# A change to a kernel

A Trainium2 kernel in raw Bass. Each change is traced through the code before it is run; then its result is given, and at the end why.

## The inputs

From the reference program:

~~~python
kernel_name = 'mk_flamingo_gated_d2_seqx_r4_ec4d10'
~~~

The reference program's inputs, by name, type and shape:

~~~text
x: float32 [4, 1024, 256]
ctx_1024: float32 [4, 77, 256]
mask_BxSxS2_bk0: bool [4, 1024, 77]
mask_1x1xSxS2_bk0: bool [1, 1, 1024, 77]
g_xattn: float32 [2]
g_ffn: float32 [2]
L0_xattn_Wq: float32 [256, 256]
L0_xattn_Wk: float32 [256, 256]
L0_xattn_Wv: float32 [256, 256]
L0_ffn_A: float32 [6, 100, 16]
L0_ffn_B: float32 [6, 16, 256]
L0_ffn_w_gate: float32 [256, 6]
L0_ffn_wt_w: float32 [256, 256]
L0_ffn_wt_b: float32 [256]
L0_ffn_wd_w: float32 [256, 256]
L0_ffn_wd_b: float32 [256]
L0_ffn_scale: float32 [1]
L1_xattn_Wv: float32 [16, 16]
L1_xattn_Wk: float32 [16, 16]
L1_xattn_Wq: float32 [16, 16]
L1_xattn_Wo: float32 [256, 256]
L1_xattn_bo: float32 [256]
L1_ffn_g_info: float32 [12, 2, 256]
L1_ffn_W_qkv: float32 [256, 768]
L1_ffn_W_proj: float32 [256, 256]
L1_ffn_b_proj: float32 [256]
~~~

## The kernel

This version passes the check below. Parts that the changes do not touch are left out, as marked.

~~~python
from contextlib import ExitStack
import numpy as np
import concourse.bass as bass
from concourse import mybir
F32 = mybir.dt.float32
BF16 = mybir.dt.bfloat16
U8 = mybir.dt.uint8
ALU = mybir.AluOpType
ACT = mybir.ActivationFunctionType
AX = mybir.AxisListType.X
B, S, C = 4, 1024, 256
KX = 77
H, D = 16, 16
E, L, R = 6, 100, 16
REG = 5
P = 128
T = B * S
NT = T // P
NC = T // 512
TB = S // P
UNITS = B * 4
# ... lines 22 to 26 left out
NEG_ROW, POS_ROW, MAX_ROW = 96, 97, 98
def build_program(nc, ins, out):
    ctx = ExitStack()
    with ctx:
        def sb(name, shape, dt=F32):
            return ctx.enter_context(nc.sbuf_tensor(name, shape, dt))
        def sem(name):
            return ctx.enter_context(nc.semaphore(name))
        X = sb("X", [P, NT, C])
        R1 = sb("R1", [P, 8192])
        R2 = sb("R2", [P, 8192])
        R3 = sb("R3", [P, 8192])
        R4 = sb("R4", [P, 4096])
        XNT = R1[:, :].rearrange("p (j t) -> p j t", j=2)
        XN = sb("XN", [P, 2, 4, C])
        stats = sb("stats", [P, NT, 6])
        mv = sb("mv", [P, NT, 2])
        rstd = sb("rstd", [P, NT])
        mhalf = sb("mhalf", [P, NT])
# ... lines 46 to 52 stand in the diff
        W = sb("W", [P, 4608])
        at = [0]
        def w(n):
            at[0] += n
            assert at[0] <= 4608
            return W[:, at[0] - n:at[0]]
        def w2(n):
            return w(2 * n).rearrange("p (j n) -> p j n", j=2)
# ... lines 61 to 73 left out
        BW = sb("BW", [P, C])
        BWt = sb("BWt", [P, 2, 97])
        wo1 = sb("wo1", [P, 2, C])
        wproj = sb("wproj", [P, 2, C])
        bo1 = sb("bo1", [P, C])
        bp2 = sb("bp2", [P, C])
        w16 = sb("w16", [P, 3, 16])
        bd = sb("bd", [P, 3, P])
        blk = sb("blk", [P, 8])
        R2f = R2[:, :]
# ... lines 84 to 88 left out
        s_const = sem("constants_made")
        s_gt = sem("gates_tanh")
        s_ks = sem("setup_product")
        s_ksc = sem("setup_copied")
        s_st = sem("stats_done")
        s_ag = sem("aggregated")
        s_rs = sem("rstd_done")
        s_xn = sem("chunk_normalised")
# ... lines 97 to 102 stand in the diff
        V0 = R2f[0:KX, 1232:2256].rearrange("p (b n) -> p b n", b=B)
        P0 = R2f[0:KX, 2256:6352].rearrange("p (b n) -> p b n", b=B)
        V0s = R2f[0:KX, 6352:7376].rearrange("p (b n) -> p b n", b=B)
        M0 = R3f[0:KX, 0:1024].bitcast(U8).rearrange("p (b n) -> p b n", b=B)
        masked = R3f[0:KX, 1024:1025]
        mx0 = small[0:KX, 0:4]
        nb0 = small[0:KX, 4:8]
        den0 = small[0:KX, 8:12]
        rd0 = small[0:KX, 12:16]
        graw = small[:, 16:20]
# ... lines 113 to 122 left out
        OHT = R4[0:98, 0:2048].bitcast(BF16)
# ... lines 124 to 128 left out
        zfix = R4[:, 2048:4096].rearrange("p (u n) -> p u n", u=2)
        gmx = small[:, 32:64]
        eq6 = small[:, 64:256].rearrange("p (i e) -> p i e", e=E)
        gm2 = small[:, 256:288]
        wtie = small[:, 288:294]
        amx = small[:, 296:328].rearrange("p (i o) -> p i o", o=1)
        asum = small[:, 328:360].rearrange("p (i o) -> p i o", o=1)
        arec = small[:, 360:392].rearrange("p (i o) -> p i o", o=1)
        fscale = small[:, 392:393]
# ... lines 138 to 175 left out
        k1T = R5[:, 0:616].rearrange("p (j n) -> p j n", j=2)
        kr1 = R5[:, 616:1232].rearrange("p (j n) -> p j n", j=2)
        kpart = R5[:, 1232:2156].bitcast(BF16).rearrange("p (a j n) -> p a j n", a=3, j=2)
        P1 = R3f[0:KX, 0:4096].rearrange("p (u j n) -> p u j n", u=2, j=4)
        PB = R3f[:, 4096:7168].bitcast(BF16).rearrange("p (u a j n) -> p u a j n", u=2, a=3, j=2)
        xres = R4[:, 2048:4096].rearrange("p (u j n) -> p u j n", u=2, j=2)
        Xs = [v.bitcast(BF16).rearrange("p (j n) -> p j n", j=4)
              for v in (R4[0:SR1, 0:2048], R5[0:SR1, 0:2048], R5[0:SR1, 2048:4096])]
        On = R1[:, :].rearrange("p (i c) -> p i c", i=NT)
        OnT = R3f[:, 0:2048].rearrange("p (u j n) -> p u j n", u=2, j=2)
        M1 = small[:, 400:464].rearrange("p (u q j) -> p u q j", u=2, q=8)
        Mn = small[:, 464:528].rearrange("p (u q j) -> p u q j", u=2, q=8)
        rc1 = small[:, 528:544].rearrange("p (q j) -> p q j", q=4)
# ... lines 189 to 229 left out
        for m in range(2 * UNITS):
# ... lines 231 to 235 left out
        QP = nc.dram_tensor("q_parts", (3, B * C, S), BF16).ap()
        KP = nc.dram_tensor("k_parts", (3, B * C, S), BF16).ap()
        MR = nc.dram_tensor("max_rows", (2, 16, P), BF16).ap()
        CR = nc.dram_tensor("class_rows", (4, B, 4, S), BF16).ap()
        KT = R2[:, :].rearrange("p (j t) -> p j t", j=2)
        V2 = R3[:, :].rearrange("p (u k n) -> p u k n", u=UNITS, k=TB)
        On2 = R1[:, :].rearrange("p (k u n) -> p k (u n)", u=UNITS, k=TB)
        PB2 = R5[:, 0:3072].bitcast(BF16).rearrange("p (u a j n) -> p u a j n", u=2, a=3, j=2)
# ... lines 244 to 254 stand in the diff
        Oe2 = XNf[:, 0:1024].rearrange("p (u n) -> p u n", u=2)
        mro = XNf[0:16, 1024:1152].bitcast(BF16).rearrange("p (u n) -> p u n", u=2)
        crow = XNf[0:1, 0:2048].bitcast(BF16)
        Pn = W[:, 0:1024]
        PnT = W[:, 1024:2048].rearrange("p (k n) -> p k n", k=TB)
        Qbd = W[:, 2048:2560].rearrange("p (b j n) -> p b j n", b=B, j=2)
# ... lines 261 to 267 stand in the diff
        blk32 = sm2[:, 840:872]
        qgb = sm2[:, 872:936].rearrange("p (j g) -> p j g", j=2)
        sums = W[:, 3840:4352]
        BBm = sm2[:, 24:152]
        Rfull = sm2[:, 152:192].rearrange("p (g r) -> p g r", g=8)
        Rsel = sm2[:, 192:197]
        rmask = sm2[:, 200:208]
        regm = sm2[:, 208:240]
        QR = sm2[:, 240:280].rearrange("p (j b r) -> p j b r", j=2, b=B)
        simc = sm2[:, 280:312]
        cls = sm2[:, 312:440].rearrange("p (k i) -> p k i", k=4)
        tmp32 = sm2[:, 440:472]
        mm2 = sm2[:, 472:474]
        mmr = sm2[0:2, 474:475]
        mmd = sm2[0:2, 476:478]
        ones2 = sm2[0:2, 480:608]
        mmb = sm2[:, 608:610]
        rng = sm2[:, 610:611]
        rrg = sm2[:, 611:612]
        clsT = sm2[:, 612:676].bitcast(BF16)
        onesb = sm2[0:1, 676:708].bitcast(BF16)
        rmx = sm2[:, 708:712]
        rnm = sm2[:, 712:716]
        rden = sm2[:, 716:720]
        rrd = sm2[:, 720:724]
        MX = sm2[:, 728:760].rearrange("p (u q j) -> p u q j", u=2, q=4)
        rc2 = sm2[:, 792:808].rearrange("p (q j) -> p q j", q=4)
        simr = sm2[:, 808:840]
# ... lines 296 to 301 left out
        s_xb2 = sem("bias2_added")
# ... lines 303 to 328 left out
        s_clw2 = sem("register_key_row_written")
        s_crl = sem("register_key_row_loaded")
        s_rq = sem("register_scores")
        s_rm = sem("register_chain")
        s_rex = sem("register_probs")
        s_rpt = sem("register_probs_transposed")
        s_rpc = sem("register_probs_copied")
        s_rv = sem("register_values")
# ... lines 337 to 343 stand in the diff
        s_turn = sem("turn_filled")
        s_tfree = sem("turn_free")
        s_sco = sem("scores2")
        s_sfree = sem("score_bank_free")
        s_pv2 = sem("values2_product")
        s_oe2 = sem("out2_copied")
        s_vst = sem("values_staged")
        s_vpre = sem("value_stage_preset")
        s_rc2 = sem("out2_recip")
        s_avg = sem("registers_averaged")
        s_out = sem("output_written")
# ... lines 355 to 360 stand in the diff
            for a in left[:n]:
                PROLOGUE.append(("tile", a))
                if a == 15:
                    PROLOGUE.append(("rows", 0))
            del left[:n]
        add_tiles(2)
        for b in range(B):
            if b + 1 < B:
                PROLOGUE.append(("register scores", b + 1))
            add_tiles(2)
            PROLOGUE.append(("register transposes", b))
            add_tiles(2)
            PROLOGUE.append(("register values", b))
            add_tiles(1)
            PROLOGUE.append(("register sum", b))
# ... lines 376 to 381 stand in the diff
        PLAN[19].append(("rows", 0))
        PLAN[18].append(("out", 0))
        PLAN_LAST = [[] for _ in range(32)] + [[("out", 1)]]
        PLAN_LAST[1].append(("rows", 1))
        PLAN_LAST[18].append(("out", 0))
        TURNS0 = 33
        TURNS = sum(len(x) for x in PLAN)
        flat, flat_last = sum(PLAN, []), sum(PLAN_LAST, [])
        ROWS1, ROWS0, ROWS1_LAST = flat.index(("rows", 1)), flat.index(("rows", 0)), flat_last.index(("rows", 1))
# ... lines 391 to 393 left out
        def _(sp):
            def load_x(b):
                sp.dma_start(X[:, TB * b:TB * b + TB, :],
                             ins["x"][b].rearrange("(i p) c -> p i c", p=P)).then_inc(s_x[b], 16)
            load_x(0)
            for dst, src in ((ctxT, ins["ctxT"]), (wk0, ins["wk0T"]), (wq0, ins["wq0"]), (wv0, ins["wv0T"])):
                sp.dma_start(dst, src.rearrange("(j p) n -> p j n", p=P)).then_inc(s_w0, 16)
# ... lines 401 to 404 left out
            for i, n in enumerate(("g_xattn", "g_ffn")):
                sp.dma_start(graw[:, 2 * i:2 * i + 2],
                             ins[n].rearrange("(a n) -> a n", a=1).to_broadcast([P, 2])).then_inc(s_g, 16)
# ... lines 408 to 417 left out
            sp.dma_start(fscale, ins["scale"].rearrange("(a n) -> a n", a=1).to_broadcast([P, 1])).then_inc(s_wf, 16)
            sp.dma_start(wo1[:, :, :], ins["wo1T"].rearrange("(j p) n -> p j n", p=P)).then_inc(s_w1, 16)
            sp.dma_start(wproj[:, :, :], ins["wproj"].rearrange("(j p) n -> p j n", p=P)).then_inc(s_w1, 16)
            sp.dma_start(bo1[:, :], ins["bo1"].rearrange("(a n) -> a n", a=1).to_broadcast([P, C])).then_inc(s_w1, 16)
            sp.dma_start(bp2[:, :], ins["bproj"].rearrange("(a n) -> a n", a=1).to_broadcast([P, C])).then_inc(s_w1, 16)
            for i, n in enumerate(("wv1T", "wk1T", "wq1")):
# ... lines 424 to 431 left out
            for n, p in enumerate(K_ORDER):
                sp.dma_start(K1s[16 * n:16 * n + 16],
                             KXP[p].rearrange("(h d) n -> d h n", d=D)).then_inc(s_k1s, 16)
# ... lines 435 to 438 left out
            def load_x_stack(u):
# ... lines 440 to 442 left out
                for n, p in enumerate(Q_ORDER):
                    sp.dma_start(Xs[u % 3][16 * n:16 * n + 16],
                                 XP[p, 64 * hg:64 * hg + 64, S * b:S * b + S]
                                 .rearrange("(j d) t -> d j t", d=D)).then_inc(s_xs[u % 3], 16)
            write_parts(0)
            write_parts(1)
            for u in range(UNITS):
# ... lines 450 to 462 left out
            for c in range(NC):
                rows = slice(C * (c // 2), C * (c // 2) + C)
                t = slice(512 * (c % 2), 512 * (c % 2) + 512)
                sp.wait_ge(s_ql, c + 1)
                for a in range(3):
                    sp.dma_start(QP[a, rows, t].rearrange("(j p) n -> p j n", p=P), PB2[:, 0, a]).then_inc(s_qw, 16)
                sp.wait_ge(s_kl, c + 1)
                for a in range(3):
                    sp.dma_start(KP[a, rows, t].rearrange("(j p) n -> p j n", p=P), PB2[:, 1, a]).then_inc(s_kw2, 16)
            CRu = CR.rearrange("k b g t -> k (b g) t")
            def load_parts(u, j):
                for dst, parts, order in ((QST[j], QP, Q_ORDER), (KST[j], KP, K_ORDER)):
                    for n, a in enumerate(order):
                        src = parts[a].rearrange("(u j d) t -> u d j t", u=UNITS, d=D)
                        sp.dma_start(dst[16 * n:16 * n + 16], src[u]).then_inc(s_stk[j], 16)
            def load_class_rows(u, j):
                for dst, k in ((QST[j], 0), (KST[j], 2)):
                    sp.dma_start(dst[NEG_ROW:POS_ROW + 1],
                                 CRu[k:k + 2].rearrange("k u t -> u k t")[u].unsqueeze(1)
                                 .to_broadcast([2, 4, S])).then_inc(s_stk[j], 16)
# ... lines 483 to 492 stand in the diff
                    row = TB * (B * k + b)
                    sp.dma_start(CR[k, b].rearrange("g (i n) -> i g n", n=P),
                                 clsT[row:row + TB].unsqueeze(1).to_broadcast([TB, 4, P])
                                 ).then_inc(s_clw if k != 2 else s_clw2, 16)
                if k == 2:
                    sp.wait_ge(s_clw2, 16 * B)
# ... lines 499 to 532 stand in the diff
                             X[:, 4 * c:4 * c + 4, :]).then_inc(s_out, 16)
            sp.wait_ge(s_out, 16 * NC)
        @block.gpsimd
        def _(pool):
            pool.memset(identF[:, :], 0.0).then_inc(s_const, 1)
            pool.memset(blk[:, :], 1.0).then_inc(s_const, 1)
            pool.memset(mhalf[:, :], -0.5).then_inc(s_const, 1)
            pool.memset(masked, 1e-9 * 16.0).then_inc(s_const, 1)
            pool.wait_ge(s_const, 4)
            pool.affine_select(out=identF[:, :], in_=identF[:, :], compare_op=ALU.not_equal, fill=1.0,
                               base=0, pattern=[[-1, P]], channel_multiplier=1).then_inc(s_const, 1)
            pool.wait_ge(s_const, 5)
            pool.tensor_copy(identB[:, :], identF[:, :]).then_inc(s_const, 1)
            pool.affine_select(out=blk[:, :], in_=blk[:, :], compare_op=ALU.is_ge, fill=0.0,
                               base=0, pattern=[[-16, 8]], channel_multiplier=1).then_inc(s_const, 1)
            pool.wait_ge(s_const, 7)
            pool.affine_select(out=blk[:, :], in_=blk[:, :], compare_op=ALU.is_ge, fill=0.0,
                               base=15, pattern=[[16, 8]], channel_multiplier=-1).then_inc(s_const, 1)
            def ln_rstd(k):
                for b in range(B):
                    v = slice(TB * b, TB * b + TB)
# ... lines 554 to 579 left out
            for b in range(B):
                pool.wait_ge(s_xn, NC * 2 + 2 * b + 2)
                xs = X[:, TB * b:TB * b + TB, :]
                pool.tensor_tensor(xs, xs, bo1[:, :].unsqueeze(1).to_broadcast([P, TB, C]), ALU.add).then_inc(s_xb, 1)
# ... lines 584 to 588 left out
            for q in range(2):
                v = Rfull[64 * q:64 * q + 64]
                pool.affine_select(out=v, in_=v, compare_op=ALU.not_equal, fill=1.0, base=0,
                                   pattern=[[-REG, 8], [-1, REG]], channel_multiplier=1).then_inc(s_c2, 1)
                pool.wait_ge(s_c2, 5 + q)
            for b in range(B):
                pool.memset(regm[0:REG, TB * b:TB * b + 1], 1.0).then_inc(s_c2, 1)
            ln_rstd(3)
            pool.wait_ge(s_qk, 1)
            pool.wait_ge(s_qc, 3)
            pool.tensor_tensor(qgn, qgn, mhalf[:, 0:2], ALU.pow).then_inc(s_qc, 1)
            pool.tensor_scalar(bp2[:, :], bp2[:, :], gates[:, 3:4], None, ALU.mult).then_inc(s_gb2, 1)
            for c in range(NC):
                pool.wait_ge(s_qm, c + 1)
                pool.tensor_tensor(PB2[:, 0, 2], res2[:, 0], PB2[:, 0, 1], ALU.subtract).then_inc(s_ql, 1)
                pool.wait_ge(s_km, c + 1)
# ... lines 605 to 642 stand in the diff
            act.activation(gates[:, :], graw, ACT.Tanh).then_inc(s_gt, 1)
            for n, (dst, i, rows, cols) in enumerate(
                    [(kT0[:, j, :], 4 + j, P, 308) for j in range(2)]
                    + [(KW0[:, j, :], 6 + j, P, 308) for j in range(2)]):
                act.wait_ge(s_ks, n + 1)
                act.copy(dst, bank(i)[0:rows, 0:cols]).then_inc(s_ksc, 1)
            for n in range(2):
                act.wait_ge(s_ks, 5 + n)
# ... lines 651 to 658 left out
            for b in range(B):
                act.wait_ge(s_nb0, 3 * b + 3)
                act.activation(P0[:, b, :], bank(4 + 2 * (b % 2), 2)[0:KX, :], ACT.Exp, bias=nb0[:, b:b + 1],
# ... lines 662 to 679 left out
            for c in range(NC):
                v = attn[:, 4 * c:4 * c + 4, :]
                act.wait_ge(s_ad, c + 1)
                act.activation(v, v, ACT.Exp, scale=C ** -0.5).then_inc(s_ae, 1)
# ... lines 684 to 691 left out
            for c in range(NC):
                act.wait_ge(s_dl, c + 1)
                act.activation(comb[:, 4 * c:4 * c + 4, :],
                               bank(2 * (c % 2), 2).rearrange("p (i n) -> p i n", i=4), ACT.Exp,
# ... lines 696 to 699 left out
            def part_h(n, src):
# ... lines 701 to 704 left out
                act.copy(PB[:, c % 2, 0, n % 2], src).then_inc(s_ph, 1)
# ... lines 706 to 715 left out
            for j in range(2):
                act.copy(V1a[:, :, 8 * j:8 * j + 8, 0:D],
                         bank(4 + j)[0:KX, :].rearrange("p (b h d) -> p b h d", b=B, h=8)).then_inc(s_v1c, 1)
            def max_rows1(m):
# ... lines 720 to 722 left out
                act.copy(Xs[m // 2 % 3][SR:SR1, :, 512 * (m % 2):512 * (m % 2) + 512],
                         bank(2)[SR:SR1, :].unsqueeze(1).to_broadcast([4, 4, 512])).then_inc(s_mrc, 1)
            max_rows1(0)
            max_rows1(1)
            for m in range(2 * UNITS):
# ... lines 728 to 731 left out
                for j in range(4):
                    n = 4 * m + j
                    act.wait_ge(s_sc, n + 1)
                    act.activation(P1[:, m % 2, j, :], bank_of("score", n)[0:KX, :], ACT.Exp,
                                   scale=0.25).then_inc(s_e1, 1)
                if m + 2 < 2 * UNITS:
# ... lines 738 to 778 left out
            for b in range(B):
                act.wait_ge(s_rm, 2 * b + 2)
                if b >= 1:
                    act.wait_ge(s_rpt, b)
                act.activation(Pn, bank(4, 2), ACT.Exp, bias=rnm[:, b:b + 1], scale=0.25,
                               accum_out=rden[:, b:b + 1]).then_inc(s_rex, 1)
                act.wait_ge(s_rpt, b + 1)
                if b >= 1:
# ... lines 787 to 820 stand in the diff
                if c >= 2:
                    act.wait_ge(s_wo, n - 1)
                act.copy(OnT2[:, c % 2], bank(2 * (c % 2), 2).rearrange("p (j t) -> p j t", j=2)).then_inc(s_onc, 1)
        @block.tensor
        def _(pe):
            def keep_warm(i, n):
                for _ in range(n):
                    pe.matmul(bank(i), identB[:, :], identB[:, :].unsqueeze(1).to_broadcast([P, 4, P]),
# ... lines 829 to 860 left out
            def scores0(b):
# ... lines 862 to 866 left out
                for q in range(2):
                    for i in range(2):
                        mm = pe.matmul(bank(4 + 2 * (b % 2) + q)[0:KX, :], KW0[:, i, KX * b:KX * b + KX],
                                       XNT[:, i, S * b + 512 * q:S * b + 512 * q + 512],
# ... lines 871 to 1028 left out
            def scores1(m):
# ... lines 1030 to 1034 left out
                for j in range(4):
                    n = 4 * m + j
                    if u + 1 < UNITS:
                        max_product1(u + 1, (4 * q + j,))
                    o = take_bank("score", n)[0:KX, :]
                    t = slice(512 * q, 512 * q + 512)
# ... lines 1041 to 1062 left out
            for m in range(2 * UNITS):
# ... lines 1064 to 1068 left out
                if m + 2 < 2 * UNITS:
                    max_transposes1(m + 2)
            values1(2 * UNITS - 1)
            out_transposes1(2 * UNITS - 2)
            out_transposes1(2 * UNITS - 1)
# ... lines 1074 to 1081 left out
            pe.wait_ge(s_on, 2 * UNITS)
# ... lines 1083 to 1128 left out
            for c in range(NC):
                t = slice(512 * c, 512 * c + 512)
# ... lines 1131 to 1164 left out
            def register_scores(b):
                if b >= 1:
                    pe.wait_ge(s_rex, b)
                for q in range(2):
                    t = slice(S * b + 512 * q, S * b + 512 * q + 512)
# ... lines 1170 to 1173 left out
                mm.then_inc(s_rq, 1)
            def register_transposes(b):
# ... lines 1176 to 1178 left out
                for k in range(TB):
# ... lines 1180 to 1182 left out
            def register_values(b):
                pe.wait_ge(s_rpc, b + 1)
                for j in range(2):
                    for k in range(TB):
                        mm = pe.matmul(bank(6)[64 * j:64 * j + 64, 0:P], PnT[:, k, 64 * j:64 * j + 64],
                                       V2[:, 4 * b + 2 * j:4 * b + 2 * j + 2, k, :],
                                       start=(k == 0), stop=(k == TB - 1))
                mm.then_inc(s_rv, 1)
            def register_sum(b):
                pe.wait_ge(s_rk, 2 * b + 2)
                pe.matmul(bank(7)[0:REG, 0:C], Rsel, omk.rearrange("p j n -> p (j n)"),
                          start=True, stop=True).then_inc(s_rsm, 1)
            def take_turn(n, k):
                pe.wait_ge(s_tfree, n + 1)
                return bank(2 * (k % 2), 2)
            def max_tile(n, k, a, j):
# ... lines 1199 to 1206 stand in the diff
                pe.transpose(pl[0:16, 0:P], MX[:, half].rearrange("p j q -> p (j q)"), identF[:, :]).then_inc(s_turn, 1)
            def out_turn(n, k, half, seen):
                pl = take_turn(n, k)
                pe.wait_ge(s_oe2, seen)
                for i in range(4):
                    mm = pe.transpose(pl[:, P * i:P * i + P], Oe2[:, half, P * i:P * i + P], identF[:, :])
# ... lines 1213 to 1219 stand in the diff
                    mm = pe.matmul(bank(7)[32 * h:32 * h + 32, :], VST[j][:, k, h, :], PR[:, s % 2, h, :],
                                   start=(k == 0), stop=(k == TB - 1))
# ... lines 1222 to 1234 stand in the diff
                        if what == "tile":
                            max_tile(base + k, k, arg, jn)
                        elif what == "rows":
                            max_rows(base + k, k, arg)
                        else:
                            out_turn(base + k, k, arg, 2 * u + 2 + arg)
# ... lines 1241 to 1247 stand in the diff
                        break
# ... lines 1249 to 1268 stand in the diff
            for what, arg in PROLOGUE:
                if what == "register scores":
                    register_scores(arg)
                elif what == "register transposes":
                    register_transposes(arg)
                elif what == "register values":
                    register_values(arg)
                elif what == "register sum":
# ... lines 1277 to 1289 stand in the diff
                scores2(0, i // 4, i % 4, 0)
                if i < LEAD:
                    max_tile(n + i, n + i + 1, 32 - LEAD + i, 0)
# ... lines 1293 to 1303 stand in the diff
                if c >= 2:
                    pe.wait_ge(s_onc, n - 1)
                for j in range(2):
                    for i in range(4):
                        b, t = c // 2, 4 * (c % 2) + i
                        mm = pe.transpose(bank(2 * (c % 2) + j)[:, P * i:P * i + P],
                                          On2[:, t, C * b + P * j:C * b + P * j + P], identF[:, :])
                mm.then_inc(s_onT, 1)
# ... lines 1312 to 1326 left out
        def _(dve):
            def ln_stats(k, before):
                for b in range(B):
                    before(b)
                    for i in range(TB * b, TB * b + TB):
                        dve.bn_stats(stats[:, i, :], X[:, i, :]).then_inc(s_st, 1)
                    for i in range(TB * b, TB * b + TB):
# ... lines 1334 to 1359 left out
            def maximum0(b):
                sc = bank(4 + 2 * (b % 2), 2)[0:KX, :]
                dve.wait_ge(s_s0, b + 1)
                dve.copy_predicated(sc, M0[:, b, :], masked.to_broadcast([KX, S])).then_inc(s_nb0, 1)
# ... lines 1364 to 1373 left out
            def xattn0_batch(b):
# ... lines 1375 to 1379 left out
                for g in range(4):
                    dve.wait_ge(s_o0, 4 * b + g + 1)
                    xs = X[:, TB * b + 2 * g:TB * b + 2 * g + 2, :]
# ... lines 1383 to 1395 left out
            for i in range(3):
                dve.tensor_tensor(bd[:, i, :].rearrange("p (g d) -> p g d", g=8),
                                  w16[:, i, :].unsqueeze(1).to_broadcast([P, 8, 16]),
                                  blk[:, :].unsqueeze(2).to_broadcast([P, 8, 16]), ALU.mult).then_inc(s_bd, 1)
# ... lines 1400 to 1404 left out
            dve.tensor_tensor(eq6, G, gmx.unsqueeze(2).to_broadcast([P, NT, E]), ALU.is_equal).then_inc(s_gc, 1)
            dve.wait_ge(s_gc, 2)
            dve.tensor_tensor(eq6, eq6, wtie.unsqueeze(1).to_broadcast([P, NT, E]), ALU.mult).then_inc(s_gc, 1)
# ... lines 1408 to 1410 left out
            dve.tensor_tensor(eq6, eq6, gm2.unsqueeze(2).to_broadcast([P, NT, E]), ALU.is_equal).then_inc(s_gc, 1)
            dve.wait_ge(s_gc, 5)
            dve.tensor_copy(OH96[:, :, 0:NB16].rearrange("p i (e r) -> p i e r", e=E),
                            eq6.unsqueeze(3).to_broadcast([P, NT, E, R])).then_inc(s_gc, 1)
            dve.memset(OH96[:, :, NB16:98], 1.0).then_inc(s_gc, 1)
            for c in range(NC):
                dve.wait_ge(s_otc, c + 1)
                v = slice(512 * c, 512 * c + 512)
# ... lines 1419 to 1428 left out
            def attn_norm(c):
                v = slice(4 * c, 4 * c + 4)
# ... lines 1431 to 1435 left out
                dve.tensor_tensor(attn[:, v, :], attn[:, v, :], arec[:, v, :].to_broadcast([P, 4, L]),
                                  ALU.mult).then_inc(s_an, 1)
            for c in range(NC):
                v = slice(4 * c, 4 * c + 4)
# ... lines 1440 to 1443 left out
                dve.tensor_tensor(attn[:, v, :], lg, amx[:, v, :].to_broadcast([P, 4, L]),
# ... lines 1445 to 1448 left out
            for c in range(NC):
                v = slice(512 * c, 512 * c + 512)
# ... lines 1451 to 1475 left out
            def residue(n, src):
# ... lines 1477 to 1480 left out
                dve.tensor_tensor(xres[:, c % 2, n % 2], src, PB[:, c % 2, 0, n % 2],
# ... lines 1482 to 1487 left out
            dve.memset(V1a[:, :, :, D:D + 1], 1.0).then_inc(s_v1m, 1)
            dve.wait_ge(s_m1, 16)
            dve.tensor_scalar(mb1, M1u, -1.0, BIG, ALU.add, ALU.mult).then_inc(s_mk1, 1)
            dve.tensor_copy(I4.rearrange("p (j n) -> p j n", j=4),
                            identB[0:KX, 0:KX].unsqueeze(1).to_broadcast([KX, 4, KX])).then_inc(s_mk1, 1)
            for g in range(4):
                sel = dve.tensor_copy(K1s[SR:SR1, 4 * g:4 * g + 4, :],
                                      identB[SR:SR1, SR:SR1].unsqueeze(2).to_broadcast([4, 4, B * KX]))
# ... lines 1496 to 1504 left out
            def maxima1(m, between=lambda: None):
                u, v = m // 2, slice(4 * (m % 2), 4 * (m % 2) + 4)
# ... lines 1507 to 1513 left out
            def normalise1(m):
# ... lines 1515 to 1520 left out
                dve.reciprocal(rc1, O[:, :, :, D]).then_inc(s_rc, 1)
                dve.wait_ge(s_rc, m + 1)
                dst = On[:, TB * b + 4 * q:TB * b + 4 * q + 4, 64 * hg:64 * hg + 64]
                dve.tensor_tensor(dst.rearrange("p q (j d) -> p q j d", j=4), O[:, :, :, 0:D],
                                  rc1.unsqueeze(3).to_broadcast([P, 4, 4, D]), ALU.mult).then_inc(s_on, 1)
# ... lines 1526 to 1532 left out
            for m in range(2 * UNITS):
                n = half_in(m)
                if m + 2 < 2 * UNITS:
# ... lines 1536 to 1543 left out
            copy_out1(2 * UNITS - 1)
            normalise1(2 * UNITS - 2)
            normalise1(2 * UNITS - 1)
# ... lines 1547 to 1561 left out
            dve.tensor_copy(BBm.rearrange("p (g d) -> p g d", g=8),
                            blk[:, :].unsqueeze(2).to_broadcast([P, 8, 16])).then_inc(s_qc, 1)
# ... lines 1564 to 1571 left out
            def keep_sums(c):
                dve.wait_ge(s_smt, c + 1)
                for kind, dst in enumerate((rn2, dt2)):
# ... lines 1575 to 1643 left out
            for j in range(2):
                dve.tensor_tensor(Qbd[:, :, j, 0:8 * REG].rearrange("p b (g r) -> p b g r", g=8),
                                  QR[:, j].unsqueeze(2).to_broadcast([P, B, 8, REG]),
                                  blk[:, :].unsqueeze(1).unsqueeze(3).to_broadcast([P, B, 8, REG]),
# ... lines 1648 to 1651 left out
            def register_maximum(b):
                dve.wait_ge(s_rq, b + 1)
# ... lines 1654 to 1656 left out
            def register_masked(b):
# ... lines 1658 to 1663 left out
                for j in range(2):
                    v = slice(64 * j, 64 * j + 64)
                    dve.scalar_tensor_tensor(omk[v, j].rearrange("p (g d) -> p g d", g=8),
                                             bank(6)[v, 0:P].rearrange("p (g d) -> p g d", g=8), rrd[v, b:b + 1],
                                             rmask[v].unsqueeze(2).to_broadcast([64, 8, D]), ALU.mult,
# ... lines 1669 to 1682 left out
            def normalise2(n, k, u, half):
# ... lines 1684 to 1686 left out
                dve.reciprocal(rc2, O[:, :, :, D]).then_inc(s_rc2, 1)
                dve.wait_ge(s_rc2, 2 * u + half + 1 + B)
                dst = On2[:, 4 * half:4 * half + 4, bass.ds(64 * u, 64)].rearrange("p q (j d) -> p q j d", j=4)
                dve.tensor_tensor(dst, O[:, :, :, 0:D], rc2.unsqueeze(3).to_broadcast([P, 4, 4, D]),
                                  ALU.mult).then_inc(s_tfree, 1)
            dve.sem_inc(s_tfree, 2)
            n = 0
            for what, arg in PROLOGUE:
# ... lines 1695 to 1698 left out
                elif what == "register sum":
                    register_kept(arg)
                elif what == "tile":
                    reduce_tile(n, n + 1, arg)
                    n += 1
                elif what == "rows":
                    dve.wait_ge(s_rq, B)
                    rows_turn(n, n + 1, arg)
# ... lines 1707 to 1713 stand in the diff
                    for what, arg in step:
                        if what == "tile":
                            reduce_tile(base + k, k, arg)
                        elif what == "rows":
                            rows_turn(base + k, k, arg)
# ... lines 1719 to 1728 stand in the diff
                                     ALU.add).then_inc(s_avg, 1)
            for c in range(NC):
                dve.wait_ge(s_wo, NC + c + 1)
                dve.wait_ge(s_xb2, c // 2 + 1)
                xs = X[:, 4 * c:4 * c + 4, :]
                dve.scalar_tensor_tensor(xs, bank(4 + 2 * (c % 2), 2).rearrange("p (i n) -> p i n", i=4),
                                         gates[:, 3:4], xs, ALU.mult, ALU.add).then_inc(s_x3, 1)
def kernel(**inputs):
# ... lines 1737 to 1776 left out
    out = nc.dram_tensor("out_0", (B, S, C), F32, kind="ExternalOutput").ap()
# ... lines 1778 to 1780 left out
~~~

## The check

Each version is built for the chip and then run in the instruction-level simulator with its race detector on. The run must end, and the outputs must be finite and agree with the reference within bounds. A version can fail by a data race, a semaphore race, a deadlock, NaN or inf, wrong values, a read of memory that it has not written, or a refusal by the build. The simulator fills memory that was never written with NaN and refuses most reads of bytes that still belong to an earlier tile. The race detector takes semaphore waits and drains, with what follows from them, as order. Queue order serves between TensorE's matmuls and transposes, except in the row-tile case below; on another engine it does not order a compute instruction's write after an earlier compute instruction's read, whatever the distance. It also counts as data races, when nothing orders them, two engines on one PSUM bank and 32-partition quadrant, reads included; two matmuls from different row tiles of one tiling mode into one bank and quadrant; and two Pool instructions in which different Q7 cores both read or both write the same 16 partitions, the cores being counted from each operand's start partition. A wait on an engine's compute instruction covers its earlier compute instructions. Most reads of SBUF or PSUM bytes last written under another tensor's name are refused, padding included.

## Change 1, to the kernel above

~~~diff
--- before.py
+++ after.py
@@ -46,7 +46,7 @@
         identF = sb("identF", [P, P])
         identB = sb("identB", [P, P], BF16)
         gates = sb("gates", [P, 4])
-        small = sb("small", [P, 640])
+        small = sb("small", [P, 544])
         ps = ctx.enter_context(nc.psum_tensor("ps", [P, 4096], F32))
         def bank(i, n=1):
             return ps[:, 512 * i:512 * (i + n)]
@@ -97,6 +97,7 @@
         s_tr = sem("chunk_transposed")
         s_xt = sem("chunk_transpose_copied")
         R5 = sb("R5", [P, 4096])
+        KM1 = sb("KM1", [P, 2048], BF16)
         block = ctx.enter_context(nc.Block())
         kT0 = R2f[:, 0:616].rearrange("p (j n) -> p j n", j=2)
         KW0 = R2f[:, 616:1232].rearrange("p (j n) -> p j n", j=2)
@@ -244,11 +245,16 @@
         res2 = XN[:, :, :, :].rearrange("p u i c -> p u (i c)").rearrange("p u (j n) -> p u j n", j=2)
         Qf = R4[:, 0:2048].rearrange("p (u j n) -> p u j n", u=2, j=2)
         Qsq = R4[:, 2048:4096].rearrange("p (u j n) -> p u j n", u=2, j=2)
-        QST = [v.bitcast(BF16).rearrange("p (j n) -> p j n", j=4)
-               for v in (R4[:, 0:2048], R2[:, 0:2048], R2[:, 4096:6144])]
-        KST = [v.bitcast(BF16).rearrange("p (j n) -> p j n", j=4)
-               for v in (R4[:, 2048:4096], R2[:, 2048:4096], R2[:, 6144:8192])]
-        VST = [R5[:, 1024 * n:1024 * n + 1024].rearrange("p (k j d) -> p k j d", k=TB, j=4) for n in range(3)]
+        QST = [v.bitcast(BF16).rearrange("p (j n) -> p j n", j=4) for v in (R2[:, 0:2048], R2[:, 4096:6144])]
+        KST = [v.bitcast(BF16).rearrange("p (j n) -> p j n", j=4) for v in (R2[:, 2048:4096], R2[:, 6144:8192])]
+        VST = [R5[:, 1024 * n:1024 * n + 1024].rearrange("p (k j d) -> p k j d", k=TB, j=4) for n in range(2)]
+        QMH = [[R4[:, 512 * h:512 * h + 512].bitcast(BF16) for h in range(4)],
+               [v[:, 512 * h:512 * h + 512].bitcast(BF16) for v in (R4[:, 3072:4096], R5[:, 2048:3072])
+                for h in range(2)]]
+        QMP = [[R4[:, 1024 * g:1024 * g + 1024].bitcast(BF16) for g in range(2)],
+               [v.bitcast(BF16) for v in (R4[:, 3072:4096], R5[:, 2048:3072])]]
+        KM = [R4[:, 2048:3072].bitcast(BF16).rearrange("p (j n) -> p j n", j=4),
+              KM1[:, :].rearrange("p (j n) -> p j n", j=4)]
         regn = R5[0:REG, 3072:4096].rearrange("p (b c) -> p b c", b=B)
         PR = W[:, 0:4096].rearrange("p (u j n) -> p u j n", u=2, j=4)
         XNf = XN[:, :, :, :].rearrange("p u i c -> p (u i c)")
@@ -261,7 +267,7 @@
         omk = W[:, 2560:2816].rearrange("p (j n) -> p j n", j=2)
         rn2 = W[:, 2816:3328]
         dt2 = W[:, 3328:3840]
-        sm2 = sb("sm2", [P, 1024])
+        sm2 = sb("sm2", [P, 936])
         qgc = sm2[:, 0:2]
         qg2 = sm2[:, 2:4]
         qgn = sm2[:, 4:6]
@@ -337,7 +343,8 @@
         s_rk = sem("register_masked")
         s_rsm = sem("register_summed")
         s_rgn = sem("register_kept")
-        s_stk = [sem(f"stacks_loaded{n}") for n in range(3)]
+        s_stk = [sem(f"stacks_loaded{n}") for n in range(2)]
+        s_mst = [sem(f"max_stacks_loaded{n}") for n in range(2)]
         s_one = sem("max_row_factor_set")
         s_mrw = [sem(f"max_rows_in_dram{n}") for n in range(2)]
         s_row = [sem(f"max_rows_loaded{n}") for n in range(2)]
@@ -355,6 +362,13 @@
         OnT2 = W[:, 0:2048].rearrange("p (u j n) -> p u j n", u=2, j=2)
         SIM_READ, CLS_DONE = 2, 23
         STACK2_DMAS = 14
+        QM_ORDER, KM_ORDER, CLS_ROW, MROWS = (0, 0, 1), (0, 1, 0), 48, 50
+        MSTACK_DMAS = (12 + 3 * 2 + 4 + 2)
+        SCORE_BANKS = [n % 3 for n in range(63)] + [1]
+        def score_bank(n):
+            return bank(4 + SCORE_BANKS[n])
+        def bank_turn(n):
+            return next(d for d in range(1, 8) if SCORE_BANKS[n - d] == SCORE_BANKS[n])
         LEAD = 6
         PROLOGUE, left = [("register scores", 0)], list(range(32 - LEAD))
         def add_tiles(n):
@@ -376,6 +390,7 @@
             add_tiles(1)
         assert not left
         SHIFT = 2
+        SPLIT = False
         ORDER = [(n + SHIFT) % 16 for n in range(16)]
         PLAN = [[("tile", n)] for n in range(32)] + [[("out", 1)]]
         PLAN[1].append(("rows", 1))
@@ -483,10 +498,33 @@
             def load_stacks(u, j):
                 load_parts(u, j)
                 load_class_rows(u, j)
+            def load_max_parts(u, j):
+                for n, a in enumerate(QM_ORDER):
+                    src = QP[a].rearrange("(u g j d) t -> u g d j t", u=UNITS, g=2, d=D)
+                    for t in range(2):
+                        for g in range(2):
+                            sp.dma_start(QMP[j][g][64 * t + 16 * n:64 * t + 16 * n + 16]
+                                         .rearrange("p (j n) -> p j n", j=2), src[u][g]).then_inc(s_mst[j], 16)
+                for n, a in enumerate(KM_ORDER):
+                    src = KP[a].rearrange("(u j d) (h t) -> u h d j t", u=UNITS, d=D, h=2)
+                    for t in range(2):
+                        sp.dma_start(KM[j][64 * t + 16 * n:64 * t + 16 * n + 16], src[u][t]).then_inc(s_mst[j], 16)
+            def load_max_class_rows(u, j):
+                src = CRu.rearrange("k u t -> u k t")[u]
+                for t in range(2):
+                    v = slice(64 * t + CLS_ROW, 64 * t + MROWS)
+                    for g in range(2):
+                        sp.dma_start(QMP[j][g][v].rearrange("p (j n) -> p j n", j=2),
+                                     src[0:2].unsqueeze(1).to_broadcast([2, 2, S])).then_inc(s_mst[j], 16)
+                    sp.dma_start(KM[j][v], src[2:4, 512 * t:512 * t + 512].unsqueeze(1)
+                                 .to_broadcast([2, 4, 512])).then_inc(s_mst[j], 16)
+            def load_max_stacks(u, j):
+                load_max_parts(u, j)
+                load_max_class_rows(u, j)
             sp.wait_ge(s_qw, 48 * NC)
             sp.wait_ge(s_kw2, 48 * NC)
             sp.wait_ge(s_sim, NC)
-            load_parts(0, 0)
+            load_max_parts(0, 0)
             sp.wait_ge(s_sc2, CLS_DONE)
             for k in (2, 0, 1, 3):
                 for b in range(B):
@@ -499,34 +537,37 @@
                     sp.dma_start(crow.rearrange("p (b t) -> p b t", b=B),
                                  CR[2, :, 0, :].unsqueeze(0)).then_inc(s_crl, 16)
             sp.wait_ge(s_clw, 16 * 3 * B)
-            sp.wait_ge(s_one, 1)
-            load_class_rows(0, 0)
+            load_max_class_rows(0, 0)
+            load_max_stacks(1, 1)
             def store_row(j, half, filled, stored):
                 sp.wait_ge(s_tfree, filled)
                 sp.dma_start(MR[half], mro[:, half, :]).then_inc(s_mrw[half], 16)
                 sp.wait_ge(s_mrw[half], 16 * stored + 16)
                 sp.dma_start(QST[j][MAX_ROW:MAX_ROW + 1, :, 512 * half:512 * half + 512],
                              MR[half].rearrange("(h q) n -> h (q n)", h=4).unsqueeze(0)).then_inc(s_row[half], 16)
+            sp.wait_ge(s_rq, B)
+            load_parts(0, 0)
             store_row(0, 0, 2 + 17, 0)
-            sp.wait_ge(s_rq, B)
-            sp.wait_ge(s_one, 3)
-            load_stacks(1, 1)
-            load_stacks(2, 2)
+            sp.wait_ge(s_one, 1)
+            load_class_rows(0, 0)
+            load_parts(1, 1)
+            sp.wait_ge(s_one, 2)
+            load_class_rows(1, 1)
             def body_sp(u, j, last=False, load=True):
                 base = 2 + TURNS0 + TURNS * u + 1
                 store_row(j, 1, base + (ROWS1_LAST if last else ROWS1), u)
+                if load:
+                    load_max_stacks(u + 2, j)
                 if not last:
-                    store_row((j + 1) % 3, 0, base + ROWS0, u + 1)
+                    store_row(1 - j, 0, base + ROWS0, u + 1)
                 if load:
-                    sp.wait_ge(s_pv2, 2 + 16 * (u + 1))
-                    load_stacks(u + 3, j)
-            with sp.Fori(0, 4) as i:
-                for j in range(3):
-                    body_sp(3 * i + j, j)
-            body_sp(12, 0)
-            body_sp(13, 1, load=False)
-            body_sp(14, 2, load=False)
-            body_sp(15, 0, last=True, load=False)
+                    sp.wait_ge(s_sco, 64 * (u + 1))
+                    load_stacks(u + 2, j)
+            with sp.Fori(0, 7) as i:
+                for j in range(2):
+                    body_sp(2 * i + j, j)
+            body_sp(14, 0, load=False)
+            body_sp(15, 1, last=True, load=False)
             for c in range(NC):
                 sp.wait_ge(s_x3, NC + c + 1)
                 sp.dma_start(out[c // 2].rearrange("(i p) c -> p i c", p=P)[:, 4 * (c % 2):4 * (c % 2) + 4, :],
@@ -605,38 +646,33 @@
                 pool.tensor_tensor(PB2[:, 1, 2], res2[:, 1], PB2[:, 1, 1], ALU.subtract).then_inc(s_kl, 1)
             pool.wait_ge(s_kl, NC)
             pool.wait_ge(s_sim, NC)
-            pool.memset(KST[0][NEG_ROW:MAX_ROW + 1], 1.0).then_inc(s_one, 1)
-            pool.wait_ge(s_one, 1)
             pool.wait_ge(s_kw2, 48 * NC)
             pool.wait_ge(s_qw, 48 * NC)
-            for j in range(3):
+            for j in range(2):
                 pool.memset(VST[j], 0.0).then_inc(s_vpre, 1)
-            pool.wait_ge(s_vpre, 3)
-            for j in range(3):
+            pool.wait_ge(s_vpre, 2)
+            for j in range(2):
                 pool.memset(VST[j][:, :, :, D:D + 1], 1.0).then_inc(s_vpre, 1)
             pool.wait_ge(s_vf, NC)
             def stage_values(u, j):
                 pool.tensor_copy(VST[j][:, :, :, 0:D].unsqueeze(1),
                                  V2[:, bass.ds(u, 1)].rearrange("p u k (j d) -> p u k j d", j=4)).then_inc(s_vst, 1)
-            for j in range(3):
+            for j in range(2):
                 stage_values(j, j)
-            pool.wait_ge(s_vst, 3)
+            pool.wait_ge(s_vst, 2)
             pool.wait_ge(s_rq, B)
-            for j in (1, 2):
-                pool.wait_ge(s_one, j)
+            for j in range(2):
                 pool.memset(KST[j][NEG_ROW:MAX_ROW + 1], 1.0).then_inc(s_one, 1)
-            pool.wait_ge(s_one, 3)
+                pool.wait_ge(s_one, j + 1)
             pool.wait_ge(s_gb2, 1)
             pool.wait_ge(s_xn, 4 * NC)
             for b in range(B):
                 xs = X[:, TB * b:TB * b + TB, :]
                 pool.tensor_tensor(xs, xs, bp2[:, :].unsqueeze(1).to_broadcast([P, TB, C]), ALU.add).then_inc(s_xb2, 1)
-            with pool.Fori(0, 4) as i:
-                for j in range(3):
-                    pool.wait_ge(s_pv2, 2 + 16 * (3 * i + j + 1))
-                    stage_values(3 * i + j + 3, j)
-            pool.wait_ge(s_pv2, 2 + 16 * 13)
-            stage_values(15, 0)
+            with pool.Fori(0, 7) as i:
+                for j in range(2):
+                    pool.wait_ge(s_pv2, 2 + 16 * (2 * i + j + 1))
+                    stage_values(2 * i + j + 2, j)
         @block.scalar
         def _(act):
             act.wait_ge(s_g, 32)
@@ -787,34 +823,35 @@
                     act.wait_ge(s_rv, b)
                 act.copy(PnT, bank(6, 2).rearrange("p (k n) -> p k n", k=TB)).then_inc(s_rpc, 1)
             act.wait_ge(s_rv, B)
-            def exps(u, s, j):
+            def exps(u, s):
                 act.wait_ge(s_pv2, 16 * u + s + 1)
                 for h in range(4):
                     n = 4 * s + h
                     act.wait_ge(s_sco, 64 * u + n + 1)
-                    act.activation(PR[:, s % 2, h, :], bank(4 + (64 * j + n) % 3), ACT.Exp,
+                    act.activation(PR[:, s % 2, h, :], score_bank(n), ACT.Exp,
                                    scale=0.25).then_inc(s_sfree, 1)
             def copy_out2(u, half):
                 act.wait_ge(s_pv2, 16 * u + 8 * half + 10)
                 act.copy(Oe2[:, half, :], bank(7)).then_inc(s_oe2, 1)
-            def body_act(u, j, last=False):
+            def body_act(u, last=False):
                 for s in ORDER:
                     if s >= SHIFT:
-                        exps(u, s, j)
+                        exps(u, s)
                     elif not last:
-                        exps(u + 1, s, (j + 1) % 3)
+                        exps(u + 1, s)
                     if s == 8:
                         copy_out2(u, 0)
                     if s == 0:
                         copy_out2(u, 1)
-            act.sem_inc(s_sfree, 3)
+            act.sem_inc(s_sfree, 4)
             act.sem_inc(s_oe2, 1)
             for s in range(SHIFT):
-                exps(0, s, 0)
-            with act.Fori(0, 5) as i:
-                for j in range(3):
-                    body_act(3 * i + j, j)
-            body_act(15, 0, last=True)
+                exps(0, s)
+            with act.Fori(0, 7) as i:
+                for j in range(2):
+                    body_act(2 * i + j)
+            body_act(14)
+            body_act(15, last=True)
             for c in range(NC):
                 n = NC + c
                 act.wait_ge(s_onT, n + 1)
@@ -1199,8 +1236,9 @@
                 pl = take_turn(n, k)
                 q, h = a // 4, a % 4
                 for i in range(2):
-                    mm = pe.matmul(pl[:, 512 * i:512 * i + 512], QST[j][0:MAX_ROW, h, P * q:P * q + P],
-                                   KST[j][0:MAX_ROW, h, 512 * i:512 * i + 512], start=True, stop=True)
+                    v = slice(64 * i, 64 * i + MROWS)
+                    mm = pe.matmul(pl[:, 512 * i:512 * i + 512], QMH[j][h][v, P * q:P * q + P], KM[j][v, h, :],
+                                   start=True, stop=True)
                 mm.then_inc(s_turn, 1)
             def max_rows(n, k, half):
                 pl = take_turn(n, k)
@@ -1213,7 +1251,7 @@
                 mm.then_inc(s_turn, 1)
             def values2(u, s, j):
                 half, k = s // 8, s % 8
-                pe.wait_ge(s_sfree, 3 + 64 * u + 4 * s + 4)
+                pe.wait_ge(s_sfree, 4 + 64 * u + 4 * s + 4)
                 if k == 0:
                     pe.wait_ge(s_oe2, 2 * u + half + 1)
                 for h in range(4):
@@ -1222,13 +1260,13 @@
                 mm.then_inc(s_pv2, 1)
             def scores2(u, s, h, j):
                 n = 4 * s + h
-                pe.wait_ge(s_sfree, 64 * u + n + 1)
-                pe.matmul(bank(4 + (64 * j + n) % 3), KST[j][0:MAX_ROW + 1, h, P * (s % 8):P * (s % 8) + P],
+                pe.wait_ge(s_sfree, 64 * u + n + 5 - bank_turn(n))
+                pe.matmul(score_bank(n), KST[j][0:MAX_ROW + 1, h, P * (s % 8):P * (s % 8) + P],
                           QST[j][0:MAX_ROW + 1, h, 512 * (s // 8):512 * (s // 8) + 512],
                           start=True, stop=True).then_inc(s_sco, 1)
             def body_pe(u, j, loads, last=False):
                 base = TURNS0 + TURNS * u
-                jn = (j + 1) % 3
+                jn = 1 - j
                 k = 0
                 def turns(entries, k):
                     for what, arg in entries:
@@ -1241,7 +1279,8 @@
                         k += 1
                     return k
                 if not last:
-                    pe.wait_ge(s_stk[jn], 16 * STACK2_DMAS * loads)
+                    pe.wait_ge(s_mst[jn], 16 * MSTACK_DMAS * loads)
+                plan = PLAN_LAST if last else PLAN
                 for n, s in enumerate(ORDER):
                     us, js = (u, j) if s >= SHIFT else (u + 1, jn)
                     if s < SHIFT and last:
@@ -1249,20 +1288,24 @@
                     if s == 8:
                         pe.wait_ge(s_row[1], 16 * (u + 1))
                     if s == 0:
+                        pe.wait_ge(s_stk[jn], 16 * STACK2_DMAS * loads)
                         pe.wait_ge(s_row[0], 16 * (u + 2))
                     for h in range(4):
                         scores2(us, s, h, js)
-                        if h % 2 == 1:
-                            k = turns((PLAN_LAST if last else PLAN)[2 * n + h // 2], k)
+                    k = turns(plan[2 * n], k)
+                    if not SPLIT:
+                        k = turns(plan[2 * n + 1], k)
                     if s == 0:
                         values2(u, 15, j)
                     else:
                         if s == 1:
                             pe.wait_ge(s_vst, u + 2)
                         values2(us, s - 1, js)
+                    if SPLIT:
+                        k = turns(plan[2 * n + 1], k)
                 if last:
                     values2(u, 15, j)
-                turns((PLAN_LAST if last else PLAN)[32], k)
+                turns(plan[32], k)
             pe.sem_inc(s_pv2, 2)
             pe.wait_ge(s_qrr, B + 3)
             n = 0
@@ -1277,13 +1320,15 @@
                     register_sum(arg)
                 else:
                     if n == 0:
-                        pe.wait_ge(s_stk[0], 16 * STACK2_DMAS)
+                        pe.wait_ge(s_mst[0], 16 * MSTACK_DMAS)
                     if what == "tile":
                         max_tile(n, n + 1, arg, 0)
                     else:
                         pe.wait_ge(s_tfree, n + 2)
                         max_rows(n, n + 1, arg)
                     n += 1
+            pe.wait_ge(s_one, 2)
+            pe.wait_ge(s_stk[0], 16 * STACK2_DMAS)
             pe.wait_ge(s_row[0], 16)
             pe.wait_ge(s_rgn, B)
             for i in range(4 * SHIFT):
@@ -1293,11 +1338,11 @@
             pe.wait_ge(s_vst, 1)
             for s in range(SHIFT - 1):
                 values2(0, s, 0)
-            pe.wait_ge(s_one, 3)
-            with pe.Fori(0, 5) as i:
-                for j in range(3):
-                    body_pe(3 * i + j, j, i + 1 if j < 2 else i + 2)
-            body_pe(15, 0, 0, last=True)
+            with pe.Fori(0, 7) as i:
+                for j in range(2):
+                    body_pe(2 * i + j, j, i + 1 + j)
+            body_pe(14, 0, 8)
+            body_pe(15, 1, 0, last=True)
             pe.wait_ge(s_avg, 1)
             def transposes2(c):
                 n = NC + c
@@ -1707,7 +1752,7 @@
                     n += 1
             for i in range(LEAD):
                 reduce_tile(n + i, n + i + 1, 32 - LEAD + i)
-            def body_dve(u, j, last=False):
+            def body_dve(u, last=False):
                 base = TURNS0 + TURNS * u
                 k = 0
                 for step in (PLAN_LAST if last else PLAN):
@@ -1719,10 +1764,11 @@
                         else:
                             normalise2(base + k, k, u, arg)
                         k += 1
-            with dve.Fori(0, 5) as i:
-                for j in range(3):
-                    body_dve(3 * i + j, j)
-            body_dve(15, 0, last=True)
+            with dve.Fori(0, 7) as i:
+                for j in range(2):
+                    body_dve(2 * i + j)
+            body_dve(14)
+            body_dve(15, last=True)
             dve.wait_ge(s_tfree, 2 + TURNS0 + TURNS * 15 + 3)
             dve.scalar_tensor_tensor(On2[0:REG, 0, :], On2[0:REG, 0, :], 0.5,
                                      regn.rearrange("p b c -> p (b c)"), ALU.mult,
~~~

### Trace

1. Hunks in order.
 - `small` shrinks 640→544 and `sm2` 1024→936; `KM1` (2048 bf16) is new.
 - QST, KST and VST go from three stacks to two. QST/KST leave R4 for R2; QMH, QMP and KM take R4, R5[2048:3072] and KM1.
 - `s_stk` has two entries and `s_mst` is added.
 - Score banks come from `SCORE_BANKS`, with `bank_turn` in the wait.
 - SP gains max-stack loads and new waits.
 - Pool stages two VSTs and sets two KST one-rows.
 - ACT, PE and DVE loops become 7 x 2 plus units 14 and 15.
 - `max_tile` contracts 50 rows at partitions 0 and 64, and turns run after four scores.

2. Space. X 32768, R1-R3 98304, R4 and R5 32768, XN 8192, W 18432, stats/mv/rstd/mhalf 1280, identF/identB/gates 784, small 2176, BW 1024, BWt 776, wo1/wproj 4096, bo1/bp2 2048, w16 192, bd 1536, blk 32, KM1 4096, sm2 3744. The sum is 212248 bytes against about 208 KiB. That leaves about 600, a little less after padding. Lines 84-88 and others are left out, so a hidden tensor cannot be excluded. The shrunk buffers end exactly at their last printed slices, `rc1` at 544 and `qgb` at 936.

3. Max-stack shapes. `QMP[j][g]` has 2048 bf16 columns seen as (2, 1024); source `"(u g j d) t -> u g d j t"` gives [16, 2, 1024]. `QMH[j][h]` is 1024 columns at 512h words, so h = 2g + j. `KM[j]` is (4, 512), and source half t gives [16, 4, 512] into rows 64t+16n. Rows 0-47 and 64-111 hold parts; 48-49 and 112-113 hold class rows. The matmul reads `slice(64 * i, 64 * i + MROWS)`, rows 0:50 and 64:114, so every row read is written. Orders (0,0,1) and (0,1,0) pair hi·hi, hi·mid and mid·hi. Class pairs CR[0:2] against CR[2:4] match the old stack. Dropped terms only shift the maximum slightly; the same row serves numerator and denominator, so it cancels.

4. Do two row tiles meet in one bank? The matmul i writes `pl[:, 512 * i:...]`, so row tile 0 always takes the even bank and 64 the odd. A later turn in the bank waits `s_tfree`. The `s_turn` increment sits on the second matmul; the Trainium skill's tensor engine page says matmuls complete in program order even across tiles, so the first is covered.

5. DMA counts. Parts: 3·4 + 3·2 = 18; class rows: 4 + 2 = 6; total 24 = MSTACK_DMAS. Full stacks: 12 + 2 = 14. PE wants `loads` = i+1+j: u=0 needs s_mst[1] ≥ 384 (load of unit 1), u=1 needs s_mst[0] ≥ 768 (units 0, 2), u=14 needs s_mst[1] ≥ 3072 (units 1..15 odd, eight loads). s_stk matches: 224, 448, 1792.

6. First writes. R4 held Qf/Qsq and R5[2048:3072] PB2; SP waits s_qw, s_kw2 and s_sim before loading. QST/KST in R2 alias KT, read by `register_scores`; `load_parts(0, 0)` follows `sp.wait_ge(s_rq, B)`, and Pool's KST memset also follows s_rq B. Could that SP wait hang the prologue? Tiles need s_mst[0], whose DMAs precede it. The fourth register score comes before tiles 14, 15 and the rows turn. It closes.

7. Pool cores. `KST[j][NEG_ROW:MAX_ROW + 1]` starts at partition 96, so cores are counted differently from full-height operations. Before the first stands `pool.wait_ge(s_vst, 2)`, between them s_one 1, after them s_one 2. Class-row DMAs wait s_one 1 and 2, and PE waits 2 before scores. VST: zero memsets waited (s_vpre 2), the ones column is disjoint from the copies, and a wait on s_vst covers it.

8. Reloading the max stacks. In body_sp(u), `load_max_stacks(u + 2, j)` follows the store that waited for the rows-1 turn. Index is 2 (tile 0, tile 1, rows 1). The last tiles reading stack j ran in body u-1; the two earlier turns of body u read 1-j. The PE wait on s_mst[j] for unit u is already passed, so no wait sees foreign increments. u=0 follows all 32 prologue tiles.

9. Reloading QST/KST. SP waits `s_sco` ≥ 64(u+1): 64 at u=0, 896 at u=13. Scores are issued with unit u complete before unit u+1, so the count means unit u's last score. PE passed s_stk[j] for unit u at s==0 of body u-1. `store_row(1 - j, 0, ...)` writes row 98 of the other stack after s_sco ≥ 64u, so unit u-1 has stopped reading it. s_row[0] = 16(u+2) and s_row[1] = 16(u+1) match the number of stores. SP reaches the rows-0 store at plan step 19, before PE needs it at step 28.

10. Score banks. The tail is 60→0, 61→1, 62→2, 63→1, then 0→0, 1→1, 2→2. `bank_turn` gives 4 for n=0 (index -4 is 60), 2 for n=1, 4 for n=2, 3 through the middle, 2 for n=63. Exps through g-d done means s_sfree = 4 + g-d+1 = g+5-d, as written. At u=0: waits 1, 4, 3 are met by the initial 4, and n=3 needs 5, the first exp. n=32 needs exp 29. `values2` wants 4+64u+4s+4, all of step s.

11. Can the tighter turn block? Score 63 needs exp 61, which needs s_pv2 16u+16, values2(u,13), issued before step 15. Score 1 of the next unit needs exp 63, available likewise; score 3 needs its exp 0, hence values2(u,14), issued at step 15. No cycle appears. Moving turns after h=3 keeps their order, and DVE follows the same flat plan with 36 turns, even.

12. Values. Pool stages units 0, 1, then u+2 after s_pv2 ≥ 2+16(u+1), the last read of VST[j]; 2+14 = 16 stages. PE's s_vst ≥ u+2 is met by stage u+1. Copy-outs and s_oe2 counts stay 2u+2 and 2u+3. Units 14 and 15 have parities 0 and 1 on PE and SP; ACT and DVE need no parity.

13. Forecast. No fault was met in the printed lines. The riskiest new access is the max-stack reload over R4, R5 and KM1 while PE computes maxima. `store_row`'s `sp.wait_ge(s_tfree, filled)` closes it. Remaining doubt rests on the margin of about 600 bytes and hidden slices of the shrunk buffers. The version should pass.

Verdict before the run: it passes the check (chance of passing: 84 in 100).

### Result

The version passed the check. It also gave the right result on a Trainium2 chip.

## Why change 1 passed

A near version failed with a data race:

~~~text
RaceCondition: Serialization hazard (Pool instruction with Q7 core 0 writing SBUF partitions 96-111 then Pool instruction with Q7 core 6 writing SBUF partitions 96-111): the earlier instruction is Pool instruction #122 and engine Pool is only synchronized with Pool instructions through #120 when the current instruction issues; two Q7 cores both reading, or both writing, the same 16 SBUF partitions at the same time can corrupt data and hang the Pool engine (seen on trn2 hardware). Make the Pool engine wait for the earlier instruction's completion before it issues the current one.
Earlier instruction:
[cut]
~~~

From that version to this one:

~~~diff
--- before.py
+++ after.py
@@ -664,4 +664,5 @@
             for j in range(2):
                 pool.memset(KST[j][NEG_ROW:MAX_ROW + 1], 1.0).then_inc(s_one, 1)
+                pool.wait_ge(s_one, j + 1)
             pool.wait_ge(s_gb2, 1)
             pool.wait_ge(s_xn, 4 * NC)
~~~

The place most easily broken is the pair of `KST` memsets on Pool. `pool.memset(KST[j][NEG_ROW:MAX_ROW + 1], 1.0)` starts at partition 96, and by the check's rule Q7 cores are counted from the operand's start partition. Core 0 therefore writes partitions 96-111. The next Pool compute instruction, `pool.tensor_tensor(xs, xs, ...)` on X, starts at partition 0, so core 6 writes that same group.

`pool.wait_ge(s_one, j + 1)` keeps this right. It waits for 1 after the first memset and for 2 after the second, before the bias additions.

The near version differs only by lacking this wait. Its message says core 0 writes 96-111 in #122, then core 6 writes 96-111, with Pool synchronized only through #120. The likely pair is the second memset and the first bias addition. The waits on `s_gb2` and `s_xn` that stand between them do not wait on the memset. The two memsets alone would not collide, since both start at 96.

The rule comes from the message and the check's text. The earlier kernel protected the same place with `pool.wait_ge(s_one, j)` before each memset and `pool.wait_ge(s_one, 3)` after both. Before the first memset, `pool.wait_ge(s_vst, 2)` covers the full-height stage copies.

The trace in hindsight. The forecast was right. Step 7 decided it: it named the start at partition 96 and the waits `s_vst` 2, `s_one` 1 and `s_one` 2. Recounted: 212248 bytes, about 600 left; 24 and 14 DMAs; 36 turns per unit; bank distances 4, 2, 4 and 2 for n = 0, 1, 2 and 63. Step 13 called the max-stack reload the riskiest access, while the near failure lay in step 7's place. Step 2 could not see left-out tensors, and step 6 could not see every earlier use of R4 and R5. The build settles the space, and the passed check leaves no reported hazard on those buffers.

To carry over. When waits around Pool instructions are rewritten, check that for any two with different start partitions in which different Q7 cores both read or both write the same 16-partition group, whichever comes first, a wait or an explicit drain covers the earlier before the later issues; waits on other semaphores between them need not cover it.
